# A change to a kernel

A Trainium2 kernel in Tile for eight cores. Each change is traced through the code before it is run; then its result is given, and at the end why.

## The inputs

From the reference program:

~~~python
kernel_name = 'mk_macaron_d1_jaxref_r8_90b18b'
~~~

The reference program's inputs, by name, type and shape, before any split over the cores:

~~~text
L0_attn_x: bfloat16 [4, 1024, 128]
L0_attn_w_qkv: bfloat16 [384, 128]
L0_attn_w_proj: bfloat16 [128, 128]
L0_attn_b_proj: bfloat16 [128]
L0_attn_rel_bias_table: bfloat16 [32, 16]
L0_ffn_ln1_w: bfloat16 [128]
L0_ffn_ln1_b: bfloat16 [128]
L0_ffn_w_qkv: bfloat16 [128, 384]
L0_ffn_w_proj: bfloat16 [128, 128]
L0_ffn_ln2_w: bfloat16 [128]
L0_ffn_ln2_b: bfloat16 [128]
L0_ffn_gate_w: bfloat16 [128, 8]
L0_ffn_gate_b: bfloat16 [8]
L0_ffn_w1: bfloat16 [8, 128, 512]
L0_ffn_w2: bfloat16 [8, 512, 128]
~~~

## The kernel

This version passes the check below.

~~~python
import heapq
from contextlib import ExitStack
import ml_dtypes
import numpy as np
import concourse.bass as bass
import concourse.tile as tile
from concourse import mybir
F32 = mybir.dt.float32
F16 = mybir.dt.float16
BF = mybir.dt.bfloat16
I32 = mybir.dt.int32
U32 = mybir.dt.uint32
ALU = mybir.AluOpType
ACTF = mybir.ActivationFunctionType
AX = mybir.AxisListType
EPS = 1e-5
GELU_K = 0.7978845608028654
SCALE = 8.0 ** -0.5
SHIFT_FFN = 45.0
L_MIN, L_MAX = 1e-26, 1e28
GROUPS = [list(range(8))]
BOUNDS = [0, 1, 2, 3, 4, 5, 6, 7, 8, 12, 16, 23, 32, 46, 64, 91]
def input_shard_spec():
    return {}
def _tables():
    onehots = []
    for o in range(3):
        rel = 383 - 128 * o - np.arange(512)
        a = np.abs(rel)
        buck = np.zeros(512, np.int64)
        for k, lo in enumerate(BOUNDS):
            buck[a >= lo] = k
        buck = buck + np.where(rel > 0, 16, 0)
        onehots.append((buck[None, :] == np.arange(32)[:, None]).astype(np.float32))
    onehot = np.stack(onehots, 1)
    sgn = np.zeros((8, 5), np.float32)
    for c in range(8):
        w0 = min(max(c - 1, 0), 5)
        for i in range(5):
            sgn[c, i] = 1.0 if (w0 + 3 + i) % 8 > c else 0.0
    masks = np.repeat(np.arange(128)[:, None] // 8 == np.arange(16)[None, :], 128, axis=1).astype(np.float16)
    iota8 = np.tile(np.arange(8, dtype=np.float32)[None, :], (128, 1))
    rel = np.arange(2048) - 1023
    buck = np.zeros(2048, np.int64)
    for k, lo in enumerate(BOUNDS):
        buck[np.abs(rel) >= lo] = k
    buck = buck + np.where(rel > 0, 16, 0)
    wide = (buck[None, :] == np.arange(32)[:, None]).astype(np.float32)
    return wide, onehot.astype(ml_dtypes.bfloat16), sgn, masks, iota8
class Engine:
    def __init__(self, engine, now, fixed, per_elem):
        self.engine, self.now, self.fixed, self.per_elem, self.free = engine, now, fixed, per_elem, 0.0
    def __getattr__(self, name):
        op = getattr(self.engine, name)
        def call(dst, *args, **kw):
            n = 1
            for d in dst.shape[1:]:
                n *= d
            self.free = max(self.free, self.now[0]) + self.fixed + n * self.per_elem
            return op(dst, *args, **kw)
        return call
    def done(self, latency=0.2):
        return max(self.free - self.now[0], 0.0) + latency
def kernel(tc, ins, outs):
    nc = tc.nc
    now = [0.0]
    S, G, SY = nc.scalar, nc.gpsimd, nc.sync
    V = Engine(nc.vector, now, 0.14, 0.00052)
    T = Engine(nc.tensor, now, 0.02, 0.00051)
    act = Engine(nc.scalar, now, 0.051, 0.000834)
    out = outs[0]
    x_d = ins["L0_attn_x"]
    wide_np, onehot_np, sgn_np, masks_np, iota_np = _tables()
    pid = nc.partition_id()
    off = (pid + 6) // 7 + pid // 7
    w0 = pid - off
    es = ExitStack()
    with es:
        cp = es.enter_context(tc.sbuf_pool(name="const", bufs=1))
        wk = es.enter_context(tc.sbuf_pool(name="work", bufs=3))
        ps = es.enter_context(tc.psum_pool(name="ps", bufs=1))
        dr = es.enter_context(tc.tile_pool(name="dram", bufs=1, space=bass.MemoryType.DRAM))
        main_pool = tc.sbuf_pool(name="main", bufs=1)
        mp = main_pool.__enter__()
        def st(n):
            return ps.tile([128, n, 512], F32, name=f"st{n}", tag=f"st{n}", bufs=3 - n)
        queue, rank = [], [0]
        held = []
        def misc(shape=(128, 512), dt=F32):
            mine = rank[0]
            queue.append(mine)
            while min(queue) < mine or (len(held) > 2 and (held[-3] is None or held[-3] > now[0])):
                yield 0.1
            queue.remove(mine)
            held.append(None)
            return ps.tile(list(shape), dt, name="misc", tag="misc", bufs=3), len(held) - 1
        def release(n, engine=None):
            held[n] = max((engine or V).free, now[0]) + 0.1
        xr = x_d[:, :, :].flatten_outer_dims().rearrange("(b n p) d -> p b n d", p=128, n=8)
        xown = cp.tile([128, 4, 128], BF, name="xown")
        SY.dma_start(out=xown[:, 0:1, :], in_=xr[:, 0:1, bass.ds(pid, 1), :].squeeze(2))
        id16 = cp.tile([128, 128], F16, name="id16")
        S.dma_start(out=id16[:], in_=nc.inline_tensor(np.eye(128, dtype=np.float16), name="identc")[:, :])
        SY.dma_start(out=xown[:, 1:4, :], in_=xr[:, 1:4, bass.ds(pid, 1), :].squeeze(2))
        wqkv = cp.tile([128, 384], BF, name="wqkv")
        S.dma_start(out=wqkv[:], in_=ins["L0_ffn_w_qkv"][:, :])
        idbf = cp.tile([128, 128], BF, name="idbf")
        fl16 = cp.tile([128, 128], F16, name="fl16")
        zeros = cp.tile([128, 144], BF, name="zeros")
        V.memset(zeros[:], 0.0)
        mhalf = cp.tile([128, 8], F32, name="mhalf")
        V.memset(mhalf[:], -0.5)
        warm = cp.tile([128, 8], F32, name="warm")
        S.activation(warm[:], mhalf[:], ACTF.Exp)
        def col(name):
            tb = cp.tile([128, 1], BF, name=name + "_b")
            S.dma_start(out=tb[:], in_=ins[name][:].rearrange("(p o) -> p o", o=1))
            tf = cp.tile([128, 1], F32, name=name + "_f")
            S.copy(tf[:], tb[:])
            return tf
        ln1w, ln1b = col("L0_ffn_ln1_w"), col("L0_ffn_ln1_b")
        masks = cp.tile([128, 16, 128], F16, name="masks")
        S.dma_start(out=masks[:], in_=nc.inline_tensor(masks_np, name="masksc")[:, :].rearrange("p (h q) -> p h q", h=16))
        vaug, kT = {}, {}
        for b in range(4):
            vaug["f", b] = mp.tile([128, 8, 16, 9], F16, name=f"vaf{b}")
            vaug["m", b] = mp.tile([128, 8, 16, 9], BF, name=f"vam{b}")
            for k in "fm":
                kT[k, b] = mp.tile([128, 1024], F16, name=f"kT{k}{b}")
            V.memset(vaug["f", b][:, :, :, 8:9], 1.0)
            V.memset(vaug["m", b][:, 0:3, :, 8:9], 1.0)
        qz = [mp.tile([128, 16, 128], F16, name=f"qz{b}") for b in range(4)]
        lall = cp.tile([128, 12, 16], F32, name="lall")
        W = {}
        after = []
        def late(**kw):
            d = SY.dma_start(**kw)
            tc.add_manual_dep(d.ins, after[3].ins.name, mybir.DependencyInfo(mybir.DependencyClass.Sync, mybir.DependencyReason.DATA))
        def row(name, n=128):
            tb = cp.tile([128, n], BF, name=name + "_r")
            late(out=tb[:], in_=ins[name][:].partition_broadcast(128))
            return tb
        def load_weights():
            W["proj"] = cp.tile([128, 128], BF, name="wproj")
            late(out=W["proj"][:], in_=ins["L0_ffn_w_proj"][:, :])
            W["w2row"], W["b2row"] = row("L0_ffn_ln2_w"), row("L0_ffn_ln2_b")
            W["gw"] = cp.tile([128, 8], BF, name="gw")
            late(out=W["gw"][:], in_=ins["L0_ffn_gate_w"][:, :])
            W["gb"] = row("L0_ffn_gate_b", 8)
            W["iota8"] = cp.tile([128, 8], F32, name="iota8")
            late(out=W["iota8"][:], in_=nc.inline_tensor(iota_np, name="iotac")[:, :])
            W["w1"] = cp.tile([128, 8, 512], BF, name="w1")
            late(out=W["w1"][:], in_=ins["L0_ffn_w1"][:, :, :].rearrange("e d h -> d e h"))
            W["w2"] = cp.tile([128, 4, 8, 128], BF, name="w2")
            for c in range(4):
                late(out=W["w2"][:, c], in_=ins["L0_ffn_w2"][:, c * 128:(c + 1) * 128, :].rearrange("e p d -> p e d"))
        def load_tables():
            W["tb"] = tb = cp.tile([32, 16], BF, name="tb")
            late(out=tb[:], in_=ins["L0_attn_rel_bias_table"][:, :])
            ohf = cp.tile([32, 512], BF, name="ohf")
            late(out=ohf[:], in_=nc.inline_tensor(onehot_np, name="onehotc")[:, bass.ds(off, 1), :].squeeze(1))
            wa = cp.tile([128, 3, 128], BF, name="wa")
            late(out=wa[:], in_=ins["L0_attn_w_qkv"][:, :].rearrange("(n p) d -> p n d", p=128))
            wpa = cp.tile([128, 128], BF, name="wpa")
            late(out=wpa[:], in_=ins["L0_attn_w_proj"][:, :])
            W["bp"] = row("L0_attn_b_proj")
            tfar = cp.tile([128, 2, 16], BF, name="tfar")
            late(out=tfar[:, 0, :], in_=ins["L0_attn_rel_bias_table"][15, :].partition_broadcast(128))
            late(out=tfar[:, 1, :], in_=ins["L0_attn_rel_bias_table"][31, :].partition_broadcast(128))
            sg = cp.tile([128, 5], F32, name="sg")
            late(out=sg[:], in_=nc.inline_tensor(sgn_np, name="sgnc")[bass.ds(pid, 1), :].squeeze(0).partition_broadcast(128))
            late(out=fl16[:], in_=nc.inline_tensor(np.eye(128, dtype=np.float16)[:, ::-1].copy(), name="flipc")[:, :])
            G.tensor_copy(idbf[:], id16[:])
            yield 18.0
            line = cp.tile([16, 512], BF, name="line")
            p, hn = yield from misc()
            T.matmul(p[0:16, :], tb[:], ohf[:], start=True, stop=True)
            yield T.done()
            act.activation(line[:], p[0:16, :], ACTF.Exp)
            release(hn, act)
            lined = dr.tile([16, 512], BF, name="lined")
            SY.dma_start(out=lined[:], in_=line[:])
            W["ebt"] = mp.tile([128, 16, 384], BF, name="ebt")
            lbase = lined[:]
            SY.dma_start(out=W["ebt"][:], in_=bass.AP(lbase.tensor, lbase.offset, [(1, 128), (512, 16), (1, 384)]))
            yield 1.0
            efar = cp.tile([128, 2, 16], F32, name="efar")
            act.activation(efar[:], tfar[:], ACTF.Exp)
            nsg = cp.tile([128, 5], F32, name="nsg")
            V.tensor_scalar(nsg[:], sg[:], -1.0, 1.0, ALU.mult, ALU.add)
            W["farf"] = farf = cp.tile([128, 5, 16], F32, name="farf")
            for n in range(5):
                V.tensor_scalar(farf[:, n, :], efar[:, 0, :], nsg[:, n:n + 1], None, ALU.mult)
                V.scalar_tensor_tensor(farf[:, n, :], efar[:, 1, :], sg[:, n:n + 1], farf[:, n, :], ALU.mult, ALU.add)
            for b in range(4):
                V.tensor_copy(vaug["m", b][:, 3:8, :, 8:9], farf[:].unsqueeze(3))
            yield 1.0
            W["waT"] = cp.tile([128, 3, 128], BF, name="waT")
            p, hn = yield from misc((128, 1024), BF)
            for i in range(3):
                T.transpose(p[:, i * 128:(i + 1) * 128], wa[:, i, :], idbf[:])
            T.transpose(p[:, 384:512], wpa[:], idbf[:])
            yield T.done()
            V.tensor_copy(W["waT"][:], p[:, 0:384].rearrange("p (n d) -> p n d", n=3))
            W["wpaT"] = cp.tile([128, 128], BF, name="wpaT")
            V.tensor_copy(W["wpaT"][:], p[:, 384:512])
            release(hn)
        def rpow(w, n):
            r = wk.tile([128, n], F32, name="rs_d", tag=f"rs_d{n}")
            G.tensor_tensor(r[:], w, mhalf[:, 0:n], ALU.pow)
            return r
        def stats(src, n):
            st6 = wk.tile([128, n, 6], F32, name="st6", tag=f"st6_{n}")
            mv = wk.tile([128, n, 2], F32, name="mv", tag=f"mv_{n}")
            for i in range(n):
                V.bn_stats(st6[:, i, :], src[:, i, :])
            for i in range(n):
                V.bn_aggr(mv[:, i, :], st6[:, i, :])
            return mv
        def double_rs(mv, n):
            w = wk.tile([128, 2 * n], F32, name="rs_w", tag=f"rs_w{n}")
            V.tensor_scalar(w[:, 0:n], mv[:, :, 1], EPS, None, ALU.add)
            V.tensor_scalar(w[:, n:2 * n], mv[:, :, 1], 1.0 + EPS, EPS * EPS, ALU.mult, ALU.add)
            return rpow(w[:], 2 * n)
        def norm1(dst, src, m, rs):
            V.tensor_scalar(dst, src, m, rs, ALU.subtract, ALU.mult)
        def tp(dst, src, w=None, b=None):
            p, hn = yield from misc((128, 1024), F16)
            T.transpose(p[:, 0:128], src, id16[:])
            yield T.done()
            if w is None:
                after.append(V.tensor_copy(dst, p[:, 0:128]))
            else:
                after.append(V.tensor_scalar(dst, p[:, 0:128], w[:], b[:], ALU.mult, ALU.add))
            release(hn)
        def q_proj(b, wq, xT):
            p, hn = yield from misc()
            T.matmul(p[:, 0:128], wq, xT, start=True, stop=True)
            yield T.done()
            q16 = wk.tile([128, 1, 128], F16, name="q16")
            V.tensor_copy(q16[:, 0, :], p[:, 0:128])
            release(hn)
            for i in range(2):
                V.tensor_tensor(qz[b][:, 8 * i:8 * i + 8, :], q16[:].to_broadcast([128, 8, 128]), masks[:, 8 * i:8 * i + 8, :], ALU.mult)
        def kv(b, kind, wk_, wv, blocks, far=None, fast=False):
            va = vaug[kind, b]
            for i in range(2):
                p, hn = yield from misc()
                for n in range(4):
                    T.matmul(p[:, n * 128:(n + 1) * 128], wk_, blocks[4 * i + n], start=True, stop=True)
                yield T.done()
                (act.copy if fast else V.tensor_copy)(kT[kind, b][:, i * 512:(i + 1) * 512], p[:])
                release(hn, act if fast else V)
                p, hn = yield from misc()
                for n in range(4):
                    T.matmul(p[:, n * 128:(n + 1) * 128], blocks[4 * i + n], wv, start=True, stop=True)
                yield T.done()
                src = p[:].rearrange("p (n h d) -> p n h d", n=4, h=16)
                lo = 4 if far is None else (3 if i == 0 else 0)
                if lo:
                    V.tensor_copy(va[:, 4 * i:4 * i + lo, :, 0:8], src[:, 0:lo])
                if lo < 4:
                    f0 = 4 * i + lo - 3
                    V.tensor_tensor(va[:, 4 * i + lo:4 * i + 4, :, 0:8], src[:, lo:4],
                                    far[:, f0:f0 + 4 - lo, :].unsqueeze(3).to_broadcast([128, 4 - lo, 16, 8]), ALU.mult)
                release(hn)
                yield V.done()
        def project(o, w, resid, dst):
            oT = wk.tile([128, 128], F16, name="oT")
            yield from tp(oT[:], o[:])
            yield V.done()
            p, hn = yield from misc()
            T.matmul(p[:, 0:128], oT[:], w, start=True, stop=True)
            yield T.done()
            V.tensor_tensor(dst, p[:, 0:128], resid, ALU.add)
            release(hn)
        def moe(z, xcur, xnew):
            mv = stats(z[:].unsqueeze(1), 1)
            ve = wk.tile([128, 1], F32, name="rs_ve")
            V.tensor_scalar(ve[:], mv[:, :, 1], EPS, None, ALU.add)
            rs = rpow(ve[:], 1)
            x2 = wk.tile([128, 128], F32, name="x2a")
            V.scalar_tensor_tensor(x2[:], z[:], mv[:, 0, 0:1], W["w2row"][:], ALU.subtract, ALU.mult)
            G.tensor_scalar(xnew[:], z[:], 0.5, 1.0, ALU.mult, ALU.mult)
            G.tensor_tensor(xnew[:], xnew[:], xcur, ALU.add)
            yield V.done(0.5)
            xh = wk.tile([128, 128], F16, name="xh2")
            V.scalar_tensor_tensor(xh[:], x2[:], rs[:], W["b2row"][:], ALU.mult, ALU.add)
            yield V.done()
            x2T = wk.tile([128, 128], F16, name="x2T")
            yield from tp(x2T[:], xh[:])
            yield V.done()
            p, hn = yield from misc()
            T.matmul(p[:, 0:8], x2T[:], W["gw"][:], start=True, stop=True)
            yield T.done()
            lg = wk.tile([128, 8], F32, name="lg")
            V.tensor_tensor(lg[:], p[:, 0:8], W["gb"][:], ALU.add)
            release(hn)
            oh = wk.tile([128, 8], F32, name="oh")
            ohq = wk.tile([128, 8], F32, name="ohq")
            m8 = wk.tile([128, 8], F32, name="m8")
            i8 = wk.tile([128, 8], U32, name="i8")
            f8 = wk.tile([128, 1], F32, name="f8")
            V.max(m8[:], lg[:])
            V.max_index(i8[:], m8[:], lg[:])
            V.tensor_copy(f8[:], i8[:, 0:1])
            V.tensor_scalar(oh[:], W["iota8"][:], f8[:], None, ALU.is_equal)
            V.tensor_scalar(ohq[:], oh[:], 0.25, None, ALU.mult)
            xk = wk.tile([128, 8, 128], F16, name="xk")
            for e in range(8):
                if e < 3:
                    G.tensor_scalar(xk[:, e, :], xh[:], oh[:, e:e + 1], 1.0, ALU.mult, ALU.mult)
                else:
                    V.tensor_scalar(xk[:, e, :], xh[:], oh[:, e:e + 1], None, ALU.mult)
            yield V.done(0.5)
            xm = wk.tile([128, 8, 128], F16, name="xm")
            p, hn = yield from misc((128, 8, 128), F16)
            for e in range(8):
                T.transpose(p[:, e, :], xk[:, e, :], id16[:])
            yield T.done()
            V.tensor_copy(xm[:], p[:])
            release(hn)
            yield V.done()
            p, hn = yield from misc((128, 4, 128))
            for hc in range(4):
                for e in range(8):
                    T.matmul(p[:, hc, :], W["w1"][:, e, hc * 128:(hc + 1) * 128], xm[:, e, :], start=e == 0, stop=e == 7)
                yield 0.5 if hc < 3 else T.done()
            odd = wk.tile([128, 128], F32, name="odd")
            h = wk.tile([128, 4, 128], F16, name="h")
            xs = wk.tile([128, 4, 128], F16, name="xs")
            u = wk.tile([128, 4, 128], F16, name="u")
            V.tensor_copy(xs[:], p[:, 0:4, :])
            release(hn)
            V.tensor_tensor(u[:], xs[:], xs[:], ALU.mult)
            V.tensor_scalar(u[:], u[:], 0.044715 * GELU_K, GELU_K, ALU.mult, ALU.add)
            V.tensor_tensor(u[:], u[:], xs[:], ALU.mult)
            yield V.done()
            act.activation(u[:], u[:], ACTF.Tanh)
            yield act.done()
            V.tensor_scalar(u[:], u[:], 1.0, None, ALU.add)
            V.tensor_tensor(h[:], u[:], xs[:], ALU.mult)
            yield V.done()
            for i in range(2):
                p, hn = yield from misc()
                for hc in range(4):
                    T.matmul(p[:], h[:, hc, :], W["w2"][:, hc, 4 * i:4 * i + 4, :].rearrange("p e d -> p (e d)"), start=hc == 0, stop=hc == 3)
                    if hc == 1:
                        yield 0.5
                yield T.done()
                for k in range(4):
                    e = 4 * i + k
                    if e == 1:
                        V.tensor_scalar(odd[:], p[:, 128:256], ohq[:, 1:2], None, ALU.mult)
                    else:
                        a = odd if k % 2 else xnew
                        V.scalar_tensor_tensor(a[:], p[:, k * 128:(k + 1) * 128], ohq[:, e:e + 1], a[:], ALU.mult, ALU.add)
                release(hn)
            V.tensor_tensor(xnew[:], xnew[:], odd[:], ALU.add)
            yield V.done(0.3)
        def gather(key, src, dt, width=128):
            dst = mp.tile([128, 8, width], dt, name=f"ag_{key}")
            with tc.collective(replica_groups=GROUPS, shared_outs=[dst[:]], sems=1) as cc:
                (recv,) = cc.sems
                inc = cc.remote_dma_broadcast_einops(dst[:], src, remote_sem=recv, repeat="R p f -> S p R f")
                cc.wait_inc(recv, inc, acquire=[dst[:]])
            return dst
        res, x1, x2 = {}, {}, {}
        def ffn_in(b, xn, key, fast=False):
            mv = stats(xn.unsqueeze(1), 1)
            r = double_rs(mv, 1)
            yield V.done(1.1)
            xh = wk.tile([128, 128], F16, name="xho")
            norm1(xh[:], xn, mv[:, 0, 0:1], r[:, 1:2])
            yield V.done()
            xT = cp.tile([128, 128], F16, name=f"xT{key}")
            yield from tp(xT[:], xh[:], ln1w, ln1b)
            ag = gather(key, xT[:], F16)
            yield V.done()
            yield from q_proj(b, wqkv[:, 0:128], xT[:])
            y = cp.tile([128, 128], F32, name=f"y{key}")
            nm = wk.tile([128, 1], F32, name="nm")
            G.tensor_scalar(nm[:], mv[:, 0, 0:1], r[:, 0:1], -1.0, ALU.mult, ALU.mult)
            G.tensor_scalar(y[:], xn, r[:, 0:1], nm[:], ALU.mult, ALU.add)
            res[key] = y
            yield 3.0
            yield from kv(b, "f", wqkv[:, 128:256], wqkv[:, 256:384], [ag[:, n, :] for n in range(8)], fast=fast)
        def front(b):
            yield from ffn_in(b, xown[:, b, :], f"a{b}", fast=b == 0)
            ready.add((0, b))
        def post1(b, o):
            z = wk.tile([128, 128], F32, name="z")
            yield from project(o, W["proj"][:], res[f"a{b}"][:], z[:])
            x1[b] = xn = cp.tile([128, 128], F32, name=f"x1_{b}")
            yield from moe(z, xown[:, b, :], xn)
            mv = stats(xn[:].unsqueeze(1), 1)
            ve = wk.tile([128, 1], F32, name="rs_ve")
            V.tensor_scalar(ve[:], mv[:, :, 1], EPS, None, ALU.add)
            rs = rpow(ve[:], 1)
            yield V.done(1.0)
            xh = wk.tile([128, 128], F16, name="xho")
            norm1(xh[:], xn[:], mv[:, 0, 0:1], rs[:])
            G.tensor_tensor(xn[:], xn[:], W["bp"][:], ALU.add)
            yield V.done()
            xT = cp.tile([128, 2, 128], F16, name=f"xTm{b}")
            p, hn = yield from misc((128, 8, 128), F16)
            T.transpose(p[:, 0, :], xh[:], fl16[:])
            T.transpose(p[:, 1, :], xh[:], id16[:])
            yield T.done()
            V.tensor_copy(xT[:], p[:, 0:2, :])
            release(hn)
            ag = gather(f"m{b}", xT[:, 0, :], F16)
            yield V.done()
            yield from q_proj(b, W["waT"][:, 0, :], xT[:, 1, :])
            yield 2.0
            flat = ag[:].rearrange("p r f -> p (r f)")
            blocks = []
            for n in range(8):
                blk = (w0 + (10 - n if n < 3 else 8 + n)) % 8
                blocks.append(flat[:, bass.ds(blk * 128, 128)])
            yield from kv(b, "m", W["waT"][:, 1, :], W["waT"][:, 2, :], blocks, W["farf"])
            ready.add((1, b))
        def post2(b, o):
            x2[b] = xn = cp.tile([128, 128], F32, name=f"x2_{b}")
            yield from project(o, W["wpaT"][:], x1[b][:], xn[:])
            yield from ffn_in(b, xn[:], f"c{b}")
            ready.add((2, b))
        def post3(b, o):
            z = wk.tile([128, 128], F32, name="z")
            yield from project(o, W["proj"][:], res[f"c{b}"][:], z[:])
            xn = wk.tile([128, 128], F32, name="x3")
            yield from moe(z, x2[b][:], xn)
            xb = wk.tile([128, 128], BF, name="xfin")
            V.tensor_copy(xb[:], xn[:])
            ag = gather(f"o{b}", xb[:], BF)
            SY.dma_start(out=out[b, :, :].rearrange("(c p) d -> p c d", p=128), in_=ag[:])
            yield 0
        flag = cp.tile([1, 1], I32, name="flag")
        def range_check():
            flat = lall[:].rearrange("p i h -> p (i h)")
            good = wk.tile([128, 192], F32, name="good")
            V.tensor_scalar(good[:], flat, L_MIN, None, ALU.is_ge)
            V.scalar_tensor_tensor(good[:], flat, L_MAX, good[:], ALU.is_le, ALU.mult)
            cnt = cp.tile([128, 16], F32, name="cnt")
            V.memset(cnt[:], 0.0)
            V.tensor_reduce(cnt[:, 0:1], good[:], AX.X, ALU.add)
            yield V.done()
            ag = gather("cnt", cnt[:], F32, 16)
            yield 4.0
            tot = wk.tile([128, 1], F32, name="tot")
            V.tensor_reduce(tot[:], ag[:].rearrange("p r f -> p (r f)"), AX.X, ALU.add)
            ones = wk.tile([128, 1], F32, name="ones")
            V.memset(ones[:], 1.0)
            yield V.done()
            p, hn = yield from misc()
            T.matmul(p[0:1, 0:1], tot[:], ones[:], start=True, stop=True)
            yield T.done()
            V.tensor_scalar(flag[:], p[0:1, 0:1], 128.0 * 8 * 192 - 0.5, None, ALU.is_lt)
            release(hn)
        def run(gen):
            for dt in gen:
                now[0] += dt
        def exact(ep):
            id32 = ep.tile([128, 128], F32, name="id32")
            V.tensor_copy(id32[:], id16[:])
            fl32 = ep.tile([128, 128], F32, name="fl32")
            V.tensor_copy(fl32[:], fl16[:])
            wp32 = {}
            for kind, w in (("f", W["proj"]), ("m", W["wpaT"])):
                wp32[kind] = ep.tile([128, 128], F32, name=f"wp32{kind}")
                V.tensor_copy(wp32[kind][:], w[:])
            tb32 = ep.tile([32, 16], F32, name="tb32")
            V.tensor_copy(tb32[:], W["tb"][:])
            wide = ep.tile([32, 2048], F32, name="wide")
            SY.dma_start(out=wide[:], in_=nc.inline_tensor(wide_np, name="widec")[:, :])
            line = ep.tile([16, 2048], F32, name="linex")
            for i in range(4):
                p, hn = yield from misc()
                T.matmul(p[0:16, :], tb32[:], wide[:, i * 512:(i + 1) * 512], start=True, stop=True)
                V.tensor_copy(line[:, i * 512:(i + 1) * 512], p[0:16, :])
                release(hn)
            lined = dr.tile([16, 2048], F32, name="linexd")
            SY.dma_start(out=lined[:], in_=line[:])
            rows = dr.tile([16, 128, 1920], F32, name="rowsd")
            lb = lined[:]
            SY.dma_start(out=rows[:], in_=bass.AP(lb.tensor, lb.offset, [(2048, 16), (1, 128), (1, 1920)]))
            xs = ep.tile([128, 8, 128], F32, name="ex_x")
            ys = ep.tile([128, 8, 128], F32, name="ex_y")
            xb = ep.tile([128, 8, 128], BF, name="ex_b")
            xT = ep.tile([128, 1024], F16, name="ex_xT")
            xTq = ep.tile([128, 1024], F16, name="ex_xTq")
            k32 = ep.tile([128, 1024], F32, name="ex_k")
            q32 = ep.tile([128, 1024], F32, name="ex_q")
            v32 = ep.tile([128, 8, 128], F32, name="ex_v")
            qm = ep.tile([128, 128], F32, name="ex_qm")
            sb = ep.tile([128, 1024], F32, name="ex_s")
            bias = ep.tile([128, 1024], F32, name="ex_bias")
            pT = ep.tile([128, 8, 128], F32, name="ex_pT")
            oall = ep.tile([128, 128], F32, name="ex_o")
            oT = ep.tile([128, 128], F32, name="ex_oT")
            small = ep.tile([128, 4], F32, name="ex_small")
            zt = ep.tile([128, 128], F32, name="ex_z")
            xc = ep.tile([128, 128], F32, name="ex_xc")
            xn = ep.tile([128, 128], F32, name="ex_xn")
            xh = ep.tile([128, 128], F16, name="ex_xh")
            def norm(dst, src):
                mv = stats(src, 1)
                ve = wk.tile([128, 1], F32, name="rs_ve")
                V.tensor_scalar(ve[:], mv[:, :, 1], EPS, None, ALU.add)
                r = rpow(ve[:], 1)
                norm1(dst, src.squeeze(1), mv[:, 0, 0:1], r[:])
            def layer(kind):
                wq, wk_, wv = [wqkv[:, i * 128:(i + 1) * 128] if kind == "f" else W["waT"][:, i, :] for i in range(3)]
                with tc.For_i(0, 8, 1) as n:
                    V.tensor_copy(xc[:], xs[:, bass.ds(n, 1), :].squeeze(1))
                    if kind == "f":
                        norm(zt[:], xc[:].unsqueeze(1))
                        V.tensor_copy(ys[:, bass.ds(n, 1), :].squeeze(1), zt[:])
                        norm(xh[:], zt[:].unsqueeze(1))
                    else:
                        norm(xh[:], xc[:].unsqueeze(1))
                    for dst, idn in ((xT, id16), (xTq, id16 if kind == "f" else fl16)):
                        p, hn = yield from misc((128, 1024), F16)
                        T.transpose(p[:, 0:128], xh[:], idn[:])
                        if kind == "f":
                            V.tensor_scalar(dst[:, bass.ds(n * 128, 128)], p[:, 0:128], ln1w[:], ln1b[:], ALU.mult, ALU.add)
                        else:
                            V.tensor_copy(dst[:, bass.ds(n * 128, 128)], p[:, 0:128])
                        release(hn)
                for i in range(2):
                    cols = slice(i * 512, (i + 1) * 512)
                    for dst, w, src in ((k32, wk_, xT), (q32, wq, xTq)):
                        p, hn = yield from misc()
                        T.matmul(p[:], w, src[:, cols], start=True, stop=True)
                        V.tensor_copy(dst[:, cols], p[:])
                        release(hn)
                    p, hn = yield from misc()
                    for n in range(4):
                        T.matmul(p[:, n * 128:(n + 1) * 128], xT[:, (4 * i + n) * 128:(4 * i + n + 1) * 128], wv, start=True, stop=True)
                    V.tensor_copy(v32[:, 4 * i:4 * i + 4, :].rearrange("p n d -> p (n d)"), p[:])
                    release(hn)
                with tc.For_i(0, 8, 1) as n:
                    with tc.For_i(0, 16, 1) as h:
                        V.tensor_tensor(qm[:], q32[:, bass.ds(n * 128, 128)], masks[:, bass.ds(h, 1), :].squeeze(1), ALU.mult)
                        if kind == "m":
                            SY.dma_start(out=bias[:], in_=rows[bass.ds(h, 1), :, bass.ds(896 - n * 128, 1024)].squeeze(0))
                        for i in range(2):
                            cols = slice(i * 512, (i + 1) * 512)
                            p, hn = yield from misc()
                            T.matmul(p[:], qm[:], k32[:, cols], start=True, stop=True)
                            if kind == "m":
                                V.scalar_tensor_tensor(sb[:, cols], p[:], SCALE, bias[:, cols], ALU.mult, ALU.add)
                            else:
                                V.tensor_scalar(sb[:, cols], p[:], SCALE, None, ALU.mult)
                            release(hn)
                        V.tensor_reduce(small[:, 0:1], sb[:], AX.X, ALU.max)
                        V.tensor_scalar(sb[:], sb[:], small[:, 0:1], None, ALU.subtract)
                        S.activation(sb[:], sb[:], ACTF.Exp)
                        V.tensor_reduce(small[:, 1:2], sb[:], AX.X, ALU.add)
                        V.reciprocal(small[:, 2:3], small[:, 1:2])
                        for i in range(2):
                            p, hn = yield from misc()
                            for c in range(4):
                                T.transpose(p[:, c * 128:(c + 1) * 128], sb[:, (4 * i + c) * 128:(4 * i + c + 1) * 128], id32[:])
                            V.tensor_copy(pT[:, 4 * i:4 * i + 4, :].rearrange("p n d -> p (n d)"), p[:])
                            release(hn)
                        p, hn = yield from misc()
                        for c in range(8):
                            T.matmul(p[:, 0:8], pT[:, c, :], v32[:, c, bass.ds(h * 8, 8)], start=c == 0, stop=c == 7)
                        V.tensor_scalar(oall[:, bass.ds(h * 8, 8)], p[:, 0:8], small[:, 2:3], None, ALU.mult)
                        release(hn)
                    p, hn = yield from misc()
                    T.transpose(p[:, 0:128], oall[:], (id32 if kind == "f" else fl32)[:])
                    V.tensor_copy(oT[:], p[:, 0:128])
                    release(hn)
                    V.tensor_copy(xc[:], xs[:, bass.ds(n, 1), :].squeeze(1))
                    p, hn = yield from misc()
                    T.matmul(p[:, 0:128], oT[:], wp32[kind][:], start=True, stop=True)
                    if kind == "f":
                        V.tensor_tensor(zt[:], p[:, 0:128], ys[:, bass.ds(n, 1), :].squeeze(1), ALU.add)
                        release(hn)
                        yield from moe(zt, xc[:], xn)
                    else:
                        V.tensor_tensor(xn[:], p[:, 0:128], xc[:], ALU.add)
                        release(hn)
                        V.tensor_tensor(xn[:], xn[:], W["bp"][:], ALU.add)
                    V.tensor_copy(xs[:, bass.ds(n, 1), :].squeeze(1), xn[:])
            with tc.For_i(0, 4, 1) as b:
                SY.dma_start(out=xb[:], in_=xr[:, bass.ds(b, 1), :, :].squeeze(1))
                V.tensor_copy(xs[:], xb[:])
                for kind in "fmf":
                    yield from layer(kind)
                V.tensor_copy(xb[:], xs[:])
                SY.dma_start(out=out[bass.ds(b, 1), :, :].squeeze(0).rearrange("(n p) d -> p n d", p=128), in_=xb[:])
        ready = set()
        heap, count = [], [0]
        def spawn(t, gen, order):
            count[0] += 1
            heapq.heappush(heap, (t, order, count[0], gen))
        acc_free = [0.0]
        posts = [post1, post2, post3]
        def finish(layer, b, acc):
            rl = wk.tile([128, 16, 1], F32, name="rl")
            V.reciprocal(rl[:], acc[:, :, 8:9])
            o = wk.tile([128, 128], F16, name="o")
            V.tensor_tensor(o[:].rearrange("p (h d) -> p h d", h=16), acc[:, :, 0:8], rl[:].to_broadcast([128, 16, 8]), ALU.mult)
            V.tensor_copy(lall[:, layer * 4 + b, :], acc[:, :, 8])
            acc_free[0] = V.free + 0.1
            yield V.done()
            if (layer, b) == (2, 3):
                spawn(now[0] + 2.0, range_check(), 20)
            yield from posts[layer](b, o)
        def attentions():
            todo, phase = [], 0
            for layer in range(3):
                for b in range(4):
                    units = [(j, kc) for kc in range(8) for j in range(4)]
                    first = True
                    while units:
                        slot = 1 if phase % 3 else 2
                        n = min(slot, len(units))
                        phase += 1
                        todo.append((layer, b, units[:n], slot, first, n == len(units)))
                        units, first = units[n:], False
            filled, waiting, accs = [], [], {}
            def fill():
                rnd = todo.pop(0)
                layer, b, units, slot, _, _ = rnd
                kt, qt = kT["m" if layer == 1 else "f", b], qz[b]
                p = st(slot)
                for u, (j, kc) in enumerate(units):
                    T.matmul(p[:, u, :], kt[:, kc * 128:(kc + 1) * 128],
                             qt[:, 4 * j:4 * j + 4, :].rearrange("p h q -> p (h q)"), start=True, stop=True)
                filled.append((rnd, p, T.free))
            def pv(rnd, pt):
                layer, b, units, _, first, last = rnd
                va = vaug["m" if layer == 1 else "f", b]
                if first:
                    accs[b] = acc = ps.tile([128, 16, 9], F32, name="acc", tag="acc", bufs=1)
                    T.matmul(acc[:].rearrange("p h d -> p (h d)"), zeros[:, 0:128], zeros[:, 0:144], start=True, stop=True, skip_group_check=True)
                acc = accs[b]
                for u, (j, kc) in enumerate(units):
                    for k in range(4):
                        T.matmul(acc[:, 4 * j + k, :], pt[:, u, k, :], va[:, kc, 4 * j + k, :],
                                 start=False, stop=True, skip_group_check=True)
                if last:
                    acc_free[0] = None
                    spawn(now[0] + T.done(), finish(layer, b, acc), layer * 4 + b)
            def drain(keep):
                while len(waiting) > keep:
                    if waiting[0][0][4] and (acc_free[0] is None or acc_free[0] > now[0]):
                        break
                    pv(*waiting.pop(0))
            while todo or filled:
                while todo and len(filled) < 3 and todo[0][0:2] in ready:
                    fill()
                if not filled:
                    drain(0)
                    yield 0.3
                    continue
                rnd, p, free = filled.pop(0)
                layer, b, units, _, _, _ = rnd
                n = len(units)
                if free + 0.2 > now[0]:
                    yield free + 0.2 - now[0]
                pt = wk.tile([128, 2, 4, 128], BF, name="pt", bufs=12)
                act.activation(pt[:, 0:n].rearrange("p u h q -> p u (h q)"), p[:, 0:n], ACTF.Exp,
                               bias=0.0 if layer == 1 else -SHIFT_FFN, scale=SCALE)
                yield act.done(0.0)
                if todo and todo[0][0:2] in ready:
                    fill()
                near = [u for u, (j, kc) in enumerate(units) if layer == 1 and kc < 3]
                for u in near:
                    j, kc = units[u]
                    V.tensor_tensor(pt[:, u], pt[:, u], W["ebt"][:, 4 * j:4 * j + 4, 128 * kc:128 * kc + 128], ALU.mult)
                waiting.append((rnd, pt))
                drain(3 if layer == 1 else 0)
            while waiting:
                drain(0)
                yield 0.3
        def weights():
            while len(after) < 4:
                yield 0.5
            load_weights()
            yield 1.0
            yield from load_tables()
        ordered = tc.manual_schedule(engines={mybir.EngineType.PE, mybir.EngineType.Activation, mybir.EngineType.DVE})
        ordered.__enter__()
        spawn(3.6, front(0), -4)
        spawn(3.7, attentions(), -5)
        spawn(18.0, weights(), 1)
        for b in range(1, 4):
            spawn(6.0 + 3.0 * b, front(b), b - 4)
        while heap:
            t, order, _, gen = heapq.heappop(heap)
            now[0], rank[0] = t, order
            try:
                dt = next(gen)
            except StopIteration:
                continue
            spawn(t + dt, gen, order)
        ordered.__exit__(None, None, None)
        main_pool.__exit__(None, None, None)
        bad = nc.values_load(flag[0:1, 0:1], min_val=0, max_val=1)
        with tc.If(bad > 0):
            with tc.sbuf_pool(name="exact", bufs=1) as ep:
                run(exact(ep))
~~~

## The check

Each version is built for the chip and then run in the instruction-level simulator with its race detector on. The run must end, and the outputs must be finite and agree with the reference within bounds. A version can fail by a data race, a semaphore race, a deadlock, NaN or inf, wrong values, a read of memory that it has not written, or a refusal by the build. The simulator fills memory that was never written with NaN and refuses most reads of bytes that still belong to an earlier tile. Tile gives a tile its slot at its first write; tiles of one tag take their slots in the order in which the code first writes them, while other ready work may be reordered; a deadlock over slots is found when the kernel is built. The race detector takes semaphore waits and drains, with what follows from them, as order. Queue order serves between TensorE's matmuls and transposes, except in the row-tile case below; on another engine it does not order a compute instruction's write after an earlier compute instruction's read, whatever the distance. It also counts as data races, when nothing orders them, two engines on one PSUM bank and 32-partition quadrant, reads included; two matmuls from different row tiles of one tiling mode into one bank and quadrant; and two Pool instructions in which different Q7 cores both read or both write the same 16 partitions, the cores being counted from each operand's start partition. A wait on an engine's compute instruction covers its earlier compute instructions. Most reads of SBUF or PSUM bytes last written under another tensor's name are refused, padding included.

## Change 1, to the kernel above

~~~diff
--- before.py
+++ after.py
@@ -17,6 +17,7 @@
 GELU_K = 0.7978845608028654
 SCALE = 8.0 ** -0.5
 SHIFT_FFN = 45.0
+GATHER = 3.3
 L_MIN, L_MAX = 1e-26, 1e28
 GROUPS = [list(range(8))]
 BOUNDS = [0, 1, 2, 3, 4, 5, 6, 7, 8, 12, 16, 23, 32, 46, 64, 91]
@@ -121,14 +122,11 @@
         ln1w, ln1b = col("L0_ffn_ln1_w"), col("L0_ffn_ln1_b")
         masks = cp.tile([128, 16, 128], F16, name="masks")
         S.dma_start(out=masks[:], in_=nc.inline_tensor(masks_np, name="masksc")[:, :].rearrange("p (h q) -> p h q", h=16))
-        vaug, kT = {}, {}
+        send, kT, vaug = {}, {}, {}
         for b in range(4):
-            vaug["f", b] = mp.tile([128, 8, 16, 9], F16, name=f"vaf{b}")
-            vaug["m", b] = mp.tile([128, 8, 16, 9], BF, name=f"vam{b}")
-            for k in "fm":
-                kT[k, b] = mp.tile([128, 1024], F16, name=f"kT{k}{b}")
-            V.memset(vaug["f", b][:, :, :, 8:9], 1.0)
-            V.memset(vaug["m", b][:, 0:3, :, 8:9], 1.0)
+            for k in "amc":
+                send[k, b] = cp.tile([128, 272], F16, name=f"send{k}{b}")
+                V.memset(send[k, b][:, 128:272].rearrange("p (h d) -> p h d", h=16)[:, :, 8:9], 1.0)
         qz = [mp.tile([128, 16, 128], F16, name=f"qz{b}") for b in range(4)]
         lall = cp.tile([128, 12, 16], F32, name="lall")
         W = {}
@@ -192,8 +190,6 @@
             for n in range(5):
                 V.tensor_scalar(farf[:, n, :], efar[:, 0, :], nsg[:, n:n + 1], None, ALU.mult)
                 V.scalar_tensor_tensor(farf[:, n, :], efar[:, 1, :], sg[:, n:n + 1], farf[:, n, :], ALU.mult, ALU.add)
-            for b in range(4):
-                V.tensor_copy(vaug["m", b][:, 3:8, :, 8:9], farf[:].unsqueeze(3))
             yield 1.0
             W["waT"] = cp.tile([128, 3, 128], BF, name="waT")
             p, hn = yield from misc((128, 1024), BF)
@@ -233,38 +229,22 @@
             else:
                 after.append(V.tensor_scalar(dst, p[:, 0:128], w[:], b[:], ALU.mult, ALU.add))
             release(hn)
-        def q_proj(b, wq, xT):
+        def qkv(b, key, wq, wk_, wv, xq, xkv):
+            snd = send[key, b]
             p, hn = yield from misc()
-            T.matmul(p[:, 0:128], wq, xT, start=True, stop=True)
-            yield T.done()
+            T.matmul(p[:, 0:128], wk_, xkv, start=True, stop=True)
+            T.matmul(p[:, 128:256], xkv, wv, start=True, stop=True)
+            T.matmul(p[:, 256:384], wq, xq, start=True, stop=True)
+            yield T.done()
+            V.tensor_copy(snd[:, 0:128], p[:, 0:128])
+            V.tensor_copy(snd[:, 128:272].rearrange("p (h d) -> p h d", h=16)[:, :, 0:8], p[:, 128:256].rearrange("p (h d) -> p h d", h=16))
+            ag = gather(f"{key}{b}", snd[:], F16, 272)
             q16 = wk.tile([128, 1, 128], F16, name="q16")
-            V.tensor_copy(q16[:, 0, :], p[:, 0:128])
+            V.tensor_copy(q16[:, 0, :], p[:, 256:384])
             release(hn)
             for i in range(2):
                 V.tensor_tensor(qz[b][:, 8 * i:8 * i + 8, :], q16[:].to_broadcast([128, 8, 128]), masks[:, 8 * i:8 * i + 8, :], ALU.mult)
-        def kv(b, kind, wk_, wv, blocks, far=None, fast=False):
-            va = vaug[kind, b]
-            for i in range(2):
-                p, hn = yield from misc()
-                for n in range(4):
-                    T.matmul(p[:, n * 128:(n + 1) * 128], wk_, blocks[4 * i + n], start=True, stop=True)
-                yield T.done()
-                (act.copy if fast else V.tensor_copy)(kT[kind, b][:, i * 512:(i + 1) * 512], p[:])
-                release(hn, act if fast else V)
-                p, hn = yield from misc()
-                for n in range(4):
-                    T.matmul(p[:, n * 128:(n + 1) * 128], blocks[4 * i + n], wv, start=True, stop=True)
-                yield T.done()
-                src = p[:].rearrange("p (n h d) -> p n h d", n=4, h=16)
-                lo = 4 if far is None else (3 if i == 0 else 0)
-                if lo:
-                    V.tensor_copy(va[:, 4 * i:4 * i + lo, :, 0:8], src[:, 0:lo])
-                if lo < 4:
-                    f0 = 4 * i + lo - 3
-                    V.tensor_tensor(va[:, 4 * i + lo:4 * i + 4, :, 0:8], src[:, lo:4],
-                                    far[:, f0:f0 + 4 - lo, :].unsqueeze(3).to_broadcast([128, 4 - lo, 16, 8]), ALU.mult)
-                release(hn)
-                yield V.done()
+            return ag
         def project(o, w, resid, dst):
             oT = wk.tile([128, 128], F16, name="oT")
             yield from tp(oT[:], o[:])
@@ -366,31 +346,31 @@
                 cc.wait_inc(recv, inc, acquire=[dst[:]])
             return dst
         res, x1, x2 = {}, {}, {}
-        def ffn_in(b, xn, key, fast=False):
+        def ffn_in(b, xn, key):
             mv = stats(xn.unsqueeze(1), 1)
             r = double_rs(mv, 1)
             yield V.done(1.1)
             xh = wk.tile([128, 128], F16, name="xho")
             norm1(xh[:], xn, mv[:, 0, 0:1], r[:, 1:2])
             yield V.done()
-            xT = cp.tile([128, 128], F16, name=f"xT{key}")
+            xT = wk.tile([128, 128], F16, name="xT")
             yield from tp(xT[:], xh[:], ln1w, ln1b)
-            ag = gather(key, xT[:], F16)
-            yield V.done()
-            yield from q_proj(b, wqkv[:, 0:128], xT[:])
-            y = cp.tile([128, 128], F32, name=f"y{key}")
+            yield V.done()
+            ag = yield from qkv(b, key, wqkv[:, 0:128], wqkv[:, 128:256], wqkv[:, 256:384], xT[:], xT[:])
+            y = cp.tile([128, 128], F32, name=f"y{key}{b}")
             nm = wk.tile([128, 1], F32, name="nm")
             G.tensor_scalar(nm[:], mv[:, 0, 0:1], r[:, 0:1], -1.0, ALU.mult, ALU.mult)
             G.tensor_scalar(y[:], xn, r[:, 0:1], nm[:], ALU.mult, ALU.add)
-            res[key] = y
-            yield 3.0
-            yield from kv(b, "f", wqkv[:, 128:256], wqkv[:, 256:384], [ag[:, n, :] for n in range(8)], fast=fast)
+            res[key, b] = y
+            kT["f", b] = ag[:, :, 0:128]
+            vaug["f", b] = ag[:, :, 128:272].rearrange("p r (h d) -> p r h d", h=16)
+            yield GATHER
         def front(b):
-            yield from ffn_in(b, xown[:, b, :], f"a{b}", fast=b == 0)
+            yield from ffn_in(b, xown[:, b, :], "a")
             ready.add((0, b))
         def post1(b, o):
             z = wk.tile([128, 128], F32, name="z")
-            yield from project(o, W["proj"][:], res[f"a{b}"][:], z[:])
+            yield from project(o, W["proj"][:], res["a", b][:], z[:])
             x1[b] = xn = cp.tile([128, 128], F32, name=f"x1_{b}")
             yield from moe(z, xown[:, b, :], xn)
             mv = stats(xn[:].unsqueeze(1), 1)
@@ -402,32 +382,40 @@
             norm1(xh[:], xn[:], mv[:, 0, 0:1], rs[:])
             G.tensor_tensor(xn[:], xn[:], W["bp"][:], ALU.add)
             yield V.done()
-            xT = cp.tile([128, 2, 128], F16, name=f"xTm{b}")
+            xT = wk.tile([128, 2, 128], F16, name="xTm")
             p, hn = yield from misc((128, 8, 128), F16)
             T.transpose(p[:, 0, :], xh[:], fl16[:])
             T.transpose(p[:, 1, :], xh[:], id16[:])
             yield T.done()
             V.tensor_copy(xT[:], p[:, 0:2, :])
             release(hn)
-            ag = gather(f"m{b}", xT[:, 0, :], F16)
-            yield V.done()
-            yield from q_proj(b, W["waT"][:, 0, :], xT[:, 1, :])
-            yield 2.0
+            yield V.done()
+            ag = yield from qkv(b, "m", W["waT"][:, 0, :], W["waT"][:, 1, :], W["waT"][:, 2, :], xT[:, 1, :], xT[:, 0, :])
+            yield GATHER
+            kT["m", b] = mp.tile([128, 8, 128], F16, name=f"kTm{b}")
+            vaug["m", b] = mp.tile([128, 8, 16, 9], BF, name=f"vam{b}")
             flat = ag[:].rearrange("p r f -> p (r f)")
-            blocks = []
             for n in range(8):
-                blk = (w0 + (10 - n if n < 3 else 8 + n)) % 8
-                blocks.append(flat[:, bass.ds(blk * 128, 128)])
-            yield from kv(b, "m", W["waT"][:, 1, :], W["waT"][:, 2, :], blocks, W["farf"])
+                base = ((w0 + (8 + n)) % 8) * 272
+                V.tensor_copy(kT["m", b][:, n, :], flat[:, bass.ds(base, 128)])
+                vals = flat[:, bass.ds(base + 128, 144)]
+                if n < 3:
+                    V.tensor_copy(vaug["m", b][:, n].rearrange("p h d -> p (h d)"), vals)
+                else:
+                    V.tensor_tensor(vaug["m", b][:, n], vals.rearrange("p (h d) -> p h d", h=16),
+                                    W["farf"][:, n - 3, :].unsqueeze(2).to_broadcast([128, 16, 9]), ALU.mult)
+                if n == 3:
+                    yield V.done(0.0)
+            yield V.done()
             ready.add((1, b))
         def post2(b, o):
             x2[b] = xn = cp.tile([128, 128], F32, name=f"x2_{b}")
             yield from project(o, W["wpaT"][:], x1[b][:], xn[:])
-            yield from ffn_in(b, xn[:], f"c{b}")
+            yield from ffn_in(b, xn[:], "c")
             ready.add((2, b))
         def post3(b, o):
             z = wk.tile([128, 128], F32, name="z")
-            yield from project(o, W["proj"][:], res[f"c{b}"][:], z[:])
+            yield from project(o, W["proj"][:], res["c", b][:], z[:])
             xn = wk.tile([128, 128], F32, name="x3")
             yield from moe(z, x2[b][:], xn)
             xb = wk.tile([128, 128], BF, name="xfin")
@@ -629,7 +617,7 @@
                 kt, qt = kT["m" if layer == 1 else "f", b], qz[b]
                 p = st(slot)
                 for u, (j, kc) in enumerate(units):
-                    T.matmul(p[:, u, :], kt[:, kc * 128:(kc + 1) * 128],
+                    T.matmul(p[:, u, :], kt[:, kc, :],
                              qt[:, 4 * j:4 * j + 4, :].rearrange("p h q -> p (h q)"), start=True, stop=True)
                 filled.append((rnd, p, T.free))
             def pv(rnd, pt):
@@ -659,11 +647,14 @@
                     yield 0.3
                     continue
                 rnd, p, free = filled.pop(0)
-                layer, b, units, _, _, _ = rnd
+                layer, b, units, slot, _, _ = rnd
                 n = len(units)
                 if free + 0.2 > now[0]:
                     yield free + 0.2 - now[0]
-                pt = wk.tile([128, 2, 4, 128], BF, name="pt", bufs=12)
+                while sum(w[0][3] == slot for w in waiting) >= 9 - 3 * slot:
+                    yield 0.1
+                    drain(0)
+                pt = wk.tile([128, slot, 4, 128], BF, name=f"pt{slot}", tag=f"pt{slot}", bufs=11 - 3 * slot)
                 act.activation(pt[:, 0:n].rearrange("p u h q -> p u (h q)"), p[:, 0:n], ACTF.Exp,
                                bias=0.0 if layer == 1 else -SHIFT_FFN, scale=SCALE)
                 yield act.done(0.0)
@@ -672,7 +663,7 @@
                 near = [u for u, (j, kc) in enumerate(units) if layer == 1 and kc < 3]
                 for u in near:
                     j, kc = units[u]
-                    V.tensor_tensor(pt[:, u], pt[:, u], W["ebt"][:, 4 * j:4 * j + 4, 128 * kc:128 * kc + 128], ALU.mult)
+                    V.tensor_tensor(pt[:, u], pt[:, u], W["ebt"][:, 4 * j:4 * j + 4, 128 * (2 - kc):128 * (3 - kc)], ALU.mult)
                 waiting.append((rnd, pt))
                 drain(3 if layer == 1 else 0)
             while waiting:
~~~

### Trace

**Step 1, the diff in order.**
- `GATHER = 3.3`: a modelled delay that steers emission order.
- Setup: eight `vaug` and eight `kT` tiles go. Twelve `send` tiles [128,272] F16 come in, with ones in column 8 of each head.
- `load_tables`: the copy of `farf` into the `vaug["m"]` column goes.
- `q_proj` and `kv` become `qkv`: one misc bank, three matmuls, and a gather of width 272.
- `ffn_in`: `xT` moves to `wk`. `kT["f"]` and `vaug["f"]` become views of the gathered tile.
- `post1`: `xTm` moves to `wk`. Vector ops copy from register-held offsets into `kTm` and `vam`. The near order becomes `8 + n`.
- `fill`: `kt[:, kc, :]`. `pt` splits into `pt1` (8 slots) and `pt2` (5 slots) behind a wait loop. The `ebt` slice becomes `2 - kc`.

**Step 2, is every byte of `send` written before the gather reads it?** Columns 0:128 come from `V.tensor_copy(snd[:, 0:128], p[:, 0:128])`. For head h, 128+9h to 128+9h+7 come from the strided copy and 128+9h+8 from the memset. Head 15 ends at 271, so all 272 are covered under one name. Each `send[key, b]` goes out once and is not rewritten, so the memset and copies have no later writer to race with.

**Step 3, the misc bank in `qkv`.** Columns 0:128, 128:256 and 256:384 make 1536 B of a 2 KiB bank. Each matmul has `start=True`. The Trainium skill's PSUM page says `first_mm` clears bits over the bank, not data; nothing accumulates here, so earlier columns survive. VectorE reads come after all three and are traced dependencies; `release(hn)` follows the last read. K is `wk_`.T @ xkv (dims by tokens), and V is xkv.T @ wv (tokens by dims). Both orientations match the removed matmuls.

**Step 4, the FFN views.** `ag` is [128,8,272]. `kT["f", b]` is [128,8,128], so `kt[:, kc, :]` is 128 contiguous F16 elements. `va[:, kc, 4j+k, :]` starts at element 272kc+128+9(4j+k), 2-byte aligned, nine long; kc=7 and head 15 ends at 2175 of 2176. Could layer 2 replace the dictionary entry while layer 0 still reads it? `post2` for b runs only after layer 1 of b has finished, so no. The tiles `ag_a0` and `ag_c0` have different names.

**Step 5, near and far in layer 1.** Old kc=0,1,2 used blocks w0+2, w0+1, w0 with `ebt` slices 0,1,2. New kc=0 uses block w0 with slice 2, kc=1 uses w0+1 with slice 1, and kc=2 uses w0+2 with slice 0: the same pairs. For n=3 and n=7 the blocks are w0+3 and w0+7 mod 8, and `farf[:, n-3]` matches `sgn`'s `w0 + 3 + i`. `xkv` is `xT[:, 0, :]`, the flipped transpose that was gathered before; K and V are both flipped, and q uses `xT[:, 1, :]`. Is the denominator still weighted? `vals` carries the 1.0 column: n<3 copies it, and n≥3 multiplies all nine columns by `farf`. That replaces the removed copy exactly.

**Step 6, dynamic offsets on VectorE.** The largest `base` is 7·272=1904, and 1904+128+144=2176, the row's end. Inputs are F16 and F32 in SBUF with a BF16 output, all from partition 0, so no quadrant mismatch arises. The broadcast `[128,16,1]` to `[128,16,9]` fits. Eight iterations write all of `kTm` and `vam` before `ready.add((1, b))`.

**Step 7, are `W["waT"]` and `W["farf"]` written before their earlier use?** Removing `kv` moves things forward. Front 0 is ready near 10.1, 32 units take about 15, so `post1(0)` begins near 26. Projection and `moe` cost roughly 20 more, reaching `qkv` near 47. The weights generator starts near 18–18.5, waits 1 and then 18, and writes `farf` near 39 and `waT` near 40. About 7 units remain, and `ebt` at layer 1 comes later still.

**Step 8, slots of `pt`.** For slot size 1 the loop holds until fewer than 6 wait, with 8 buffers; for size 2, fewer than 3 with 5. A new tile therefore makes at most 6 of 8 or 3 of 5 whose `pv` is not yet emitted. The tile whose slot it takes already has its readers earlier in TensorE order. Can the loop spin for ever? `drain(0)` breaks only at a `first` round while `acc_free` is None or in the future. `finish` was spawned when it became None, and `yield 0.1` lets the heap run it. Rounds are (layer, b, units, slot, first, last), so `w[0][3]` is slot and n ≤ slot.

**Step 9, `xT` and `xTm` with three slots in `wk`.** Their readers are emitted about one unit after the write, while fronts are 3 apart and posts about 15 apart. Four pending at once is not reached. The `st` rotation 2,1,1 is unchanged: during the new wait no fill is emitted, so no order inverts.

**Step 10, space in bytes, 32-byte padding.**
- const: the old tiles without `xT` and `xTm` come to 38400; `send` adds 12·544=6528, giving 44928.
- main: gathers 12·4352=52224, outputs 8192, count 512, `kTm` 8192, `vam` 9216, `qz` 16384, `ebt` 12288, giving 107008.
- work: three-slot tiles 13088·3=39264; `pt1` 8·1024 and `pt2` 5·2048 make 18432, giving 57696.

The sum is 209632. The SBUF page leaves about 208 KiB, so about 3200 remain. The fallback's `exact` pool opens after `main` is released and needs less than `main` did.

**Step 11, order across cores.** Every core emits the same program. PE's first fill waits on gather a0, whose send needs only earlier PE work; VectorE's layer-1 copies wait on m gathers sent by earlier instructions. No cycle appears. Each destination is a fresh named tile with its own `wait_inc` and `acquire`. The internals of the remote broadcast at width 272 are not printed.

**Step 12, weighing.** No fault was found. The riskiest new access is PE reading `kt[:, kc, :]` straight from gathered memory; `cc.wait_inc(recv, inc, acquire=[dst[:]])` closes it. The residual doubt is the margin of about 3200 bytes and the register-offset operands on VectorE. The forecast is a pass.

Verdict before the run: it passes the check (chance of passing: 81 in 100).

### Result

The version passed the check.

## Why change 1 passed

A near version deadlocked:

~~~text
concourse.bass_interp.DeadlockException: Deadlock detected!
Tile pt_1842 (needed by I-1843, InstActivation from kernel.py::61) is waiting for a slot of tag 'pt' (without tag= or offset=, a tile's tag is its name) of pool 'work' (bufs=9); all of that tag's slots are held by pt_1757, pt_1774, pt_1787, pt_1805, pt_1812, pt_1817, pt_1822, pt_1830, pt_1837.
Tile st2_1849 (needed by I-1850, InstMatmult from kernel.py::61) is waiting for a slot of tag 'st2' (without tag= or offset=, a tile's tag is its name) of pool 'ps' (bufs=1); all of that tag's slots are held by st2_1825.
If the tiles on a line above must be live at the same time, raise bufs= for their tag or give some of them another tag.
[cut]
~~~

From that version to this one:

~~~diff
--- before.py
+++ after.py
@@ -648,9 +648,12 @@
                     continue
                 rnd, p, free = filled.pop(0)
-                layer, b, units, _, _, _ = rnd
+                layer, b, units, slot, _, _ = rnd
                 n = len(units)
                 if free + 0.2 > now[0]:
                     yield free + 0.2 - now[0]
-                pt = wk.tile([128, 2, 4, 128], BF, name="pt", bufs=9)
+                while sum(w[0][3] == slot for w in waiting) >= 9 - 3 * slot:
+                    yield 0.1
+                    drain(0)
+                pt = wk.tile([128, slot, 4, 128], BF, name=f"pt{slot}", tag=f"pt{slot}", bufs=11 - 3 * slot)
                 act.activation(pt[:, 0:n].rearrange("p u h q -> p u (h q)"), p[:, 0:n], ACTF.Exp,
                                bias=0.0 if layer == 1 else -SHIFT_FFN, scale=SCALE)
~~~

The easiest place to break is the slot count of the `pt` tiles. `drain` stops at a `first` round while `acc_free[0]` is None or still ahead of `now[0]`, so finished rounds pile up in `waiting`, and their `pv` matmuls, the last readers of their tiles, are not yet emitted.

The near version had one tag with `bufs=9` and no hold. Its message shows I-1843, an activation, needing a tenth `pt` while nine are held, and I-1850, a matmul, needing the only `st2` slot, held by st2_1825. Likely that `st2` tile awaits the blocked activation or one behind it, and the matmuls that would free a `pt` come after I-1850 in TensorE's fixed order under `manual_schedule`. The cycle was found at build, so there was no program.

Here `while sum(w[0][3] == slot for w in waiting) >= 9 - 3 * slot` holds the emitter until fewer than 6 rounds of size 1 (8 slots) or fewer than 3 of size 2 (5 slots) wait. The tile whose slot is reused therefore has its `pv` already emitted, ahead of any later fill. `yield 0.1` lets `finish` run and set `acc_free[0]`. The rule comes from the code and the message. In the earlier passing kernel `bufs=12` covered the backlog.

On a chip. No chip run of this version is shown, and a pass in the simulator leaves that open.

The trace in hindsight. The forecast was right. Step 8 decided it: 9 − 3·slot gives 6 and 3, 11 − 3·slot gives 8 and 5, and the spin ends because `finish` is on the heap. One detail of step 6 is false: it gives the outputs as BF16, but the copies into `kTm` write F16; its conclusion stands. The space sum recounts to 44928 + 107008 + 57696 = 209632, leaving about 3200 below about 212,800. Step 7's emission times and step 9's "Four pending at once is not reached" were estimates of the schedule, and step 11 leaned on the unprinted inside of the broadcast. The pass settles, for the build and the simulator, the margin of about 3200 bytes and the register-offset VectorE operands that step 12 left in doubt.

To carry over. When a change cuts the slots of a tile whose reader is emitted later on an engine held to program order, bound the rounds emitted but not yet read below the slot count, and check that the hold lets the code that clears the backlog run.
